# A change to a kernel

A Trainium2 kernel in raw Bass. Each change is traced through the code before it is run; then its result is given, and at the end why.

## The inputs

The reference program's inputs, by name, type and shape:

~~~text
x: float32 [1250, 512]
src: int32 [40000]
dst: int32 [40000]
edge_weight: float32 [40000]
L0_gnn_W_self: float32 [512, 512]
L0_gnn_W_neigh: float32 [512, 512]
L0_gnn_bias: float32 [512]
L0_gnn_gamma: float32 [512]
L0_gnn_beta: float32 [512]
L0_mix_Wq: float32 [512, 512]
L0_mix_bq: float32 [512]
L0_mix_Wk: float32 [512, 512]
L0_mix_bk: float32 [512]
L0_mix_Wv: float32 [512, 512]
L0_mix_bv: float32 [512]
L0_mix_Wo: float32 [512, 512]
L0_mix_bo: float32 [512]
L0_mix_W1: float32 [512, 256]
L0_mix_b1: float32 [256]
L0_mix_W2: float32 [256, 512]
L0_mix_b2: float32 [512]
L0_mix_g1: float32 [512]
L0_mix_be1: float32 [512]
L0_mix_g2: float32 [512]
L0_mix_be2: float32 [512]
L0_ffn_Wg: float32 [512, 16]
L0_ffn_bg: float32 [16]
L0_ffn_We: float32 [16, 512, 512]
L0_ffn_be: float32 [16, 512]
L1_gnn_W_conv: float32 [512, 128]
L1_gnn_b_conv: float32 [128]
L1_gnn_W_lin: float32 [128, 512]
L1_gnn_b_lin: float32 [512]
L1_mix_Wq: float32 [512, 512]
L1_mix_bq: float32 [512]
L1_mix_Wk: float32 [512, 512]
L1_mix_bk: float32 [512]
L1_mix_Wv: float32 [512, 512]
L1_mix_bv: float32 [512]
L1_mix_Wo: float32 [512, 512]
L1_mix_bo: float32 [512]
L1_mix_temperature: float32 [1]
L1_ffn_ln_g: float32 [512]
L1_ffn_ln_b: float32 [512]
L1_ffn_w_r: float32 [8, 512]
L1_ffn_b_r: float32 [8]
L1_ffn_W1: float32 [8, 512, 2048]
L1_ffn_b1: float32 [8, 2048]
L1_ffn_W2: float32 [8, 2048, 512]
L1_ffn_b2: float32 [8, 512]
~~~

## The kernel

This version passes the check below. Parts that the changes do not touch are left out, as marked.

~~~python
import math
from contextlib import ExitStack, contextmanager
import concourse.bass as bass
from concourse import mybir
ALU = mybir.AluOpType
ACT = mybir.ActivationFunctionType
F32 = mybir.dt.float32
F32R = mybir.dt.float32r
I32 = mybir.dt.int32
U32 = mybir.dt.uint32
BF16 = mybir.dt.bfloat16
AX_X = mybir.AxisListType.X
P = 128
D = 512
KD = D // P
NODES = 1250
NT = 125
T = NODES // NT
# ... lines 19 to 23 left out
BUCKET = 32
NB = -(-NODES // BUCKET)
# ... lines 26 to 31 left out
DST = NB * BUCKET
# ... lines 33 to 38 left out
EXPERTS = 8
DFF = 2048
GCN = 128
SLOT_TILES = (2 * NODES + EXPERTS * (P - 1)) // P
class Steps:
    def __init__(self, engine, semaphore):
        self.engine, self.semaphore = engine, semaphore
        self.before, self.done, self.round, self.per_round = 0, 0, None, 0
# ... lines 47 to 50 left out
    def step(self, instruction):
        instruction.then_inc(self.semaphore, 1)
        self.done += 1
    def settle(self):
        self.engine.wait_ge(self.semaphore, self.count())
    def link(self, instruction):
        self.step(instruction)
        self.settle()
    @contextmanager
    def rounds(self, n, per_round):
        self.before, self.done = self.before + self.done, 0
# ... lines 62 to 65 left out
        self.before, self.done, self.round = self.before + n * per_round, 0, None
def staggered(steps, per_round, first, second, third, n=T, ways=2):
# ... lines 68 to 98 left out
def column(a, t):
    return a[0:NT, t:t + 1] if isinstance(t, int) else a[0:NT, bass.ds(t, 1)]
# ... lines 101 to 104 left out
class Memory:
# ... lines 106 to 117 left out
    def clear(self):
        first = self.numbers[0]
        for i, number in enumerate(self.numbers):
            if i + 1 == len(self.numbers) or self.numbers[i + 1] != number + 1:
                self.nc.gpsimd.sem_clear(range(first, number + 1))
                first = self.numbers[min(i + 1, len(self.numbers) - 1)]
# ... lines 124 to 164 left out
class Positions:
# ... lines 166 to 170 left out
        self.chosen = flat[:, 2 * half:2 * half + NB * SECTION].rearrange("p (j b e) -> p j b e", j=BANKS, b=NB)
# ... lines 172 to 180 left out
        self.before, self.ones = m.sb("before_h", [P, P], BF16), m.sb("ones_h", [P, P], BF16)
# ... lines 182 to 186 left out
        self.groups, self.groups_i, self.first, self.last = (
            m.sb("groups", [NB, 1]), m.sb("groups_i", [NB, 1], I32), m.sb("first", [NB, 1]), m.sb("last", [NB, 1]))
# ... lines 189 to 207 left out
    def constants(self, nc, pool, g):
        s = self.s
        nc.gpsimd.memset(self.fill, -1.0).then_inc(s["made"], 1)
        nc.gpsimd.memset(self.ones[:], 1.0).then_inc(s["made"], 1)
        nc.gpsimd.memset(g.ones[:], 1.0).then_inc(s["made"], 1)
# ... lines 213 to 219 left out
        nc.gpsimd.memset(g.ident[:], 0.0).then_inc(s["made"], 1)
# ... lines 221 to 259 left out
    def bases(self, nc, dve, c, g):
# ... lines 261 to 274 left out
        v.tensor_tensor(self.base_h[:, 0, :], self.base, self.base_h[:, 1, :], ALU.subtract).then_inc(s["base_made"], 1)
# ... lines 276 to 305 left out
    def count(self, pe, g):
# ... lines 307 to 313 left out
        pe.matmul(self.ps_first, g.before[0:NB, 0:NB], self.groups[:], start=True, stop=True).then_inc(s["offset"], 1)
        pe.wait_ge(s["past_made"], 1)
        pe.matmul(self.ps_table, g.ones[0:NB, 0:1], self.past, start=True, stop=True).then_inc(s["tabled"], 1)
# ... lines 317 to 328 left out
        self.ones, self.ident = m.sb("ones", [P, P]), m.sb("ident", [P, P])
        self.before, self.iota = m.sb("before", [P, P]), m.sb("iota", [P, ONE_HOT])
        self.slots, self.gates = m.sb("slots", [P, 2, T], U32), m.sb("gates", [P, 2, T])
        self.from_slots, self.in_last = m.sb("from_slots", [P, 2, T], U32), m.sb("in_last", [P, T])
        self.dinv = m.sb("dinv", [P, T])
# ... lines 334 to 360 left out
def flow_attention(nc, A, g, arena):
    with ExitStack() as stack:
# ... lines 363 to 375 left out
        after = Cut(arena[:, 2 * T * DST + T * D:])
# ... lines 377 to 385 left out
        banks = m.psum("banks", [P, 8, D])
# ... lines 387 to 401 left out
        def _(sp):
# ... lines 403 to 413 left out
            sp.dma_start(g.slot_rows.rearrange("(n p) d -> p n d", p=P),
                         positions.zeros[:].unsqueeze(1).broadcast_to([P, g.slot_tiles, D])).then_inc(positions.s["zeroed"], 16)
            sp.dma_start(g.slot_out.rearrange("(n p) d -> p n d", p=P),
                         positions.zeros[:].unsqueeze(1).broadcast_to([P, SLOT_TILES + 1, D])).then_inc(positions.s["zeroed"], 16)
# ... lines 418 to 436 left out
        def _(dve):
# ... lines 438 to 480 left out
            dve.wait_ge(s["q_ready"], T)
            dve.wait_ge(s["k_ready"], T)
# ... lines 483 to 549 left out
        def _(act):
# ... lines 551 to 553 left out
            def copy_turned(done, ready, used, t, u):
                act.wait_ge(done, t + 3)
# ... lines 556 to 587 left out
            def gelu(t, u):
                act.wait_ge(s["h_done"], t + 3)
                act.wait_ge(s["f_done"], t + 1)
                nc.scalar.activation(hidden[:, u, 0, :], ps_a[:, 0:NT], ACT.Gelu, bias=b1[:, 0:1]).then_inc(s["h_ready"], 1)
                nc.scalar.activation(hidden[:, u, 1, :], ps_b[:, 0:NT], ACT.Gelu, bias=b1[:, 1:2]).then_inc(s["h_ready"], 1)
# ... lines 593 to 596 left out
        def _(pe):
            for n in ("turned_out", "v_done", "scaled_used", "w_used", "d_turned", "d_done", "f_turned", "h_done", "f_done"):
                pe.sem_inc(s[n], 2)
            pe.sem_inc(s["q_out"], 1)
            pe.sem_inc(s["k_out"], 1)
            pe.sem_inc(s["v_out"], 1)
            pe.sem_inc(s["d_out"], 1)
            pe.sem_inc(s["f_out"], 1)
            pe.sem_inc(s["h_ready"], 2)
# ... lines 606 to 608 left out
            ones = g.ones[0:NT, :]
            def turn(ready, done, source):
                def f(t, u):
# ... lines 612 to 615 left out
                    last.then_inc(done, 1)
# ... lines 617 to 626 left out
            def add_sums(t, u):
                pe.wait_ge(s["q_ready"], t + 1)
                pe.matmul(ps_q, ones, tile(q, t), start=is_tile(t, 0), stop=is_tile(t, T - 1))
                pe.wait_ge(s["k_ready"], t + 1)
# ... lines 631 to 656 left out
            def add_scaled(t, u):
# ... lines 658 to 661 left out
                if is_tile(t, T - 1):
                    pe.wait_ge(s["scaled_used"], T + 2)
                    pe.sem_inc(s["sums2_done"], 1)
# ... lines 665 to 668 left out
            def products(t, u):
# ... lines 670 to 676 left out
                if is_tile(t, T - 1):
                    pe.wait_ge(s["w_used"], T + 2)
                    pe.sem_inc(s["kv_done"], 1)
# ... lines 680 to 693 left out
            def ff_up(t, u):
                pe.wait_ge(s["f_ready"], t + 1)
                pe.wait_ge(s["h_ready"], t * 2 + 2)
# ... lines 697 to 701 left out
            def ff_down(t, u):
                pe.wait_ge(s["h_ready"], t * 2 + 4)
# ... lines 704 to 708 left out
            pe.wait_ge(s["h_ready"], T * 2 + 2)
            for t in range(SIDE[1], T):
                side(t)
def adjacency(nc, A, g, x, arena):
    BUFS = 4
    POOL_LOW = 1
    with ExitStack() as stack:
# ... lines 716 to 723 left out
        loaded, columns_made, rows_made, scaled, low_scaled, used, added, chain, arrived = (m.sem(n) for n in (
# ... lines 725 to 731 left out
        def over_columns(t, n, f):
            s = t * CHUNKS + (CHUNKS - n)
            part = edges[:, s:s + n, f] if isinstance(s, int) else edges[:, bass.ds(s, n), f]
            return part.unsqueeze(2).broadcast_to([P, n, P])
        @block.sync
        def _(sp):
# ... lines 738 to 740 left out
            late = 2 * T * DST + T * D
# ... lines 742 to 746 left out
        def _(pool):
            pool.wait_ge(loaded, 16)
            def build_rows(t, u):
# ... lines 750 to 752 left out
                last.then_inc(rows_made, 1)
# ... lines 754 to 759 left out
        def _(dve):
# ... lines 761 to 769 left out
            def add(t, u):
                at = dve.value_load(g.group_offset[0:1, t:t + 1] if isinstance(t, int)
                                    else g.group_offset[0:1, bass.ds(t, 1)], min_val=0, max_val=DST - BUCKET)
                dve.wait_ge(used, t + (BUFS + 1))
                dve.wait_ge(added, t + BUFS)
                part = totals[:, :, :, bass.ds(at, BUCKET)]
# ... lines 776 to 778 left out
            for b in range(T):
                own = weights[0:NT, b, b * NT:(b + 1) * NT]
                last = v.tensor_tensor(own, own, g.ident[0:NT, 0:NT], ALU.add)
# ... lines 782 to 784 left out
        def _(act):
            act.wait_ge(loaded, 16)
            def scale(t, u):
                act.wait_ge(rows_made, t + 1)
# ... lines 789 to 796 left out
        def _(pe):
            pe.sem_inc(used, BUFS)
            pe.sem_inc(added, BUFS)
            def product(t, u):
                pe.wait_ge(columns_made, t + 1)
                pe.wait_ge(added, t + 1)
                pe.wait_ge(rows_made, t + 1)
# ... lines 804 to 816 left out
class Experts:
    def __init__(self, nc, A, stack, arena):
# ... lines 819 to 821 left out
        self.b1, self.turned = m.sb("b1", [P, EXPERTS * FT]), m.sb("turned", [P, KD, P])
        self.ends, self.low_end = m.sb("ends", [P, EXPERTS], I32), m.sb("low_end", [P, 1], I32)
# ... lines 824 to 827 left out
    def load(self, sp, e, u):
        up, down = (w[e] if isinstance(e, int) else w[bass.ds(e, 1)].squeeze(0) for w in (self.up, self.down))
# ... lines 830 to 834 left out
ROOT_SEED = float(0x5F3759DF)
# ... lines 836 to 843 left out
class Scalars:
    def __init__(self, m, name):
        self.stats, self.both = m.sb(name + "_stats", [P, 2, 6]), m.sb(name + "_both", [P, T, 2])
# ... lines 847 to 870 left out
    def take_twice(self, v, c, x, t):
        self.moments(v, c, x, t)
        c.step(v.tensor_scalar(self.value[0:NT, 0:1], self.both[0:NT, t, 1:2], LN_EPS, None, ALU.add))
        c.link(v.tensor_scalar(self.value[0:NT, 1:2], self.both[0:NT, t, 1:2], 1.0 + LN_EPS, LN_EPS * LN_EPS, ALU.mult, ALU.add))
        inverse_square_root(v, c, self.roots[0:NT, t, :], self.value[0:NT, :], self.half_i[0:NT, :], self.y[0:NT, :], self.off[0:NT, :])
    def lifted(self, v, t):
        return v.tensor_scalar(column(self.lift, t), self.mean(t), -1.0, self.rstd(t), ALU.mult, ALU.mult)
# ... lines 878 to 885 left out
def scatter_rows(nc, g, choices):
    for i in choices:
        n, t = divmod(i, T)
        nc.gpsimd.indirect_dma_start(
            g.slot_rows, bass.IndirectOffsetOnAxis(ap=g.slots[0:NT, n, t:t + 1], axis=0),
# ... lines 891 to 893 left out
        last = nc.scalar.activation(out[:, k, :], turned[:, k, :], ACT.Identity, bias=x.ln_b[:, k:k + 1], scale=x.ln_g[:, k:k + 1])
    return last
def nodes(nc, A, g, x, arena, weights, counts, h):
    with ExitStack() as stack:
        m = Memory(nc, stack, "no_")
        def at(first, *shape):
            size = math.prod(shape)
            part = arena[:, first:first + size]
# ... lines 902 to 904 left out
        late = 2 * T * DST + T * D
        expert, gamma = at(late, KD, D), at(late, D)
        gate_w, gate_t = at(late + 2 * D, D), at(late + 3 * D, KD, EXPERTS_0)
        early = T * DST
# ... lines 909 to 911 left out
        sums = m.sb("sums", [P, 2 * DST])
        in_sum = sums[:].rearrange("p (m n) -> p m n", m=2)
        conv = sums[:, 0:T * GCN].rearrange("p (t n) -> p t n", t=T)
        agg_t = sums[:, T * GCN:T * GCN + NODES]
# ... lines 916 to 922 stand in the diff
        be = x.turned[:].rearrange("p k n -> p (k n)")
        in_degree, degree, positive, guess, root_y, root_off = (
            m.sb(n, [P, T]) for n in ("in_degree", "degree", "positive", "guess", "root_y", "root_off"))
        half_i = m.sb("half_i", [P, T], I32)
# ... lines 927 to 933 left out
        logits, equal, place, chosen, slot, _, *pick = small
        router, router_b = m.sb("router", [P, KD, EXPERTS]), m.sb("router_b", [P, EXPERTS])
        top = [m.sb("top_a", [P, T]), m.sb("top_b", [P, T])]
        least, odds = m.sb("least", [P, T]), m.sb("odds", [P, T])
        first_low, chosen_slot, gate_of = guess, (root_y, root_off), (degree, in_degree)
        in_tiles, ends, first_slot = (m.sb(n, [P, EXPERTS]) for n in ("in_tiles", "ends", "first_slot"))
        spare, last_tile = sums[:, 1200:1200 + 2 * T].rearrange("p (n t) -> p n t", n=2), total
        in_tiles_i, tile_expert = m.sb("in_tiles_i", [P, EXPERTS], I32), m.sb("tile_expert", [P, SLOT_TILES])
        n1 = Scalars(m, "n1")
        whole, shift = m.sb("whole", [P, T]), m.sb("shift", [P, T])
        banks = m.psum("banks", [P, 8, D])
# ... lines 945 to 952 stand in the diff
        block = stack.enter_context(nc.Block())
        def turn_bank(key):
            return banks[:, 4 + TURN[key] % 2, :]
        def y_bank(t):
            return banks[0:NT, (0, 7)[t % 2], :]
        @block.sync
        def _(sp):
# ... lines 960 to 968 left out
            load_matrix(sp, w_conv, A["L1_gnn_W_conv"], s["qkv_in"])
            for buffer, name in ((bq, "mix_bq"), (bk, "mix_bk"), (bv, "mix_bv"), (b_lin, "gnn_b_lin"), (bo, "mix_bo")):
                load_row(sp, buffer, A["L1_" + name], s["qkv_in"])
# ... lines 972 to 978 stand in the diff
                sp.dma_start(buffer[:], A["L1_ffn_" + name].rearrange("(k p) -> p k", p=P),
                             allow_slow_non_contiguous=True).then_inc(s["rest_in"], 16)
            sp.wait_ge(s["agg_done"], len(spans))
            x.load(sp, 0, 0)
            sp.wait_ge(s["rows_made"], T)
            sp.wait_ge(s["out_done"], T)
# ... lines 985 to 987 left out
        def _(pool):
            total = in_sum[r, 0, MID:]
# ... lines 990 to 994 left out
            total = in_sum[r, 1, :]
# ... lines 996 to 1006 left out
            pool.wait_ge(s["slots_ready"], 1)
            scatter_rows(nc, g, range(EARLY))
        @block.scalar
        def _(act):
            def evacuate(key, to, bank):
                n = TURN[key]
                act.wait_ge(s["turned_out"], n + 1)
                nc.scalar.copy(to, bank).then_inc(s["moved_out"], 1)
            evacuate(("gate_w", 0), gate_t, turn_bank(("gate_w", 0))[:, 0:KD * EXPERTS_0].rearrange("p (k e) -> p k e", k=KD))
            def ec_normal(t):
# ... lines 1017 to 1019 left out
                nc.scalar.activation(normed[r, t % 2, :], tile(g.x, t), ACT.Identity, bias=column(n1.lift, t),
# ... lines 1021 to 1029 left out
            act.wait_ge(s["dinv_spread"], 1)
            for i, span in enumerate(spans):
                nc.scalar.copy(agg_t[:, span], banks[:, 1 + i, 0:span.stop - span.start]).then_inc(s["dinv_moved"], 1)
# ... lines 1033 to 1041 left out
            act.wait_ge(s["comp_in"], 1)
            nc.scalar.activation(alloc[r], alloc[r], ACT.Sigmoid).then_inc(s["comp_ready"], 1)
            nc.scalar.activation(comp[r], comp[r], ACT.Exp).then_inc(s["comp_ready"], 1)
            def value_out(t):
                if t >= 2:
                    act.wait_ge(s["out_done"], t - 1)
                evacuate(("value", t), turned[:, t % 2, :], turn_bank(("value", t))[:, 0:KD * NT])
            def row_out(t):
                if t >= 2:
                    act.wait_ge(s["logits_done"], t - 1)
# ... lines 1052 to 1054 left out
            def lift(t):
                act.wait_ge(s["h_ready"], t + 1)
                nc.scalar.activation(tile(g.xn, t), tile(g.x, t), ACT.Identity, bias=column(shift, t),
                                     scale=n1.second(t)).then_inc(s["rows_made"], 1)
                nc.scalar.activation(tile(g.x, t), tile(g.x, t), ACT.Identity, bias=column(n1.lift, t),
                                     scale=column(whole, t)).then_inc(s["lifted"], 1)
# ... lines 1061 to 1068 left out
            act.wait_ge(s["odds_in"], 1)
            nc.scalar.activation(odds[r, :], odds[r, :], ACT.Exp).then_inc(s["odds2_ready"], 1)
            act.wait_ge(s["first_turned"], 1)
            turned_in(nc, x.turned, banks[:, 3, :].rearrange("p (k n) -> p k n", k=KD), x)
        @block.vector
        def _(dve):
            v = nc.vector
            c = Steps(dve, s["chain"])
            v.reduce_sum(in_sum[r, 0, 0:MID], counts[r, :, 0:MID].rearrange("p b n -> p n b"), AX_X).then_inc(s["summed"], 1)
            def degrees_in(i):
                part = in_degree[r, i * HALF_T:(i + 1) * HALF_T]
                dve.wait_ge(s["degrees"], i + 1)
                c.link(v.tensor_scalar(part, banks[r, (6, 3)[i], i * HALF_T:(i + 1) * HALF_T], 1.0, None, ALU.max))
# ... lines 1082 to 1084 left out
            def combine(t):
                dve.wait_ge(s["product_done"], t + 1)
                v.scalar_tensor_tensor(tile(g.x, t), banks[r, t % 3, :], column(in_degree, t), tile(g.x, t),
                                       ALU.mult, ALU.add).then_inc(s["taken"], 1)
                dve.wait_ge(s["taken"], t + 1)
                n1.take(v, c, tile(g.x, t), t)
                c.link(v.scalar_tensor_tensor(tile(g.x, t), tile(g.x, t), n1.mean(t), gamma[r], ALU.subtract, ALU.mult))
                c.link(v.scalar_tensor_tensor(tile(g.x, t), tile(g.x, t), n1.rstd(t), tile(h, t), ALU.mult, ALU.add))
                n1.take(v, c, tile(g.x, t), t)
# ... lines 1094 to 1101 stand in the diff
                c.link(v.tensor_tensor(g.dinv[r, :], guess[r, :], positive[r, :], ALU.mult))
            for t in range(T):
# ... lines 1104 to 1111 stand in the diff
            c.link(v.scalar_tensor_tensor(logit[:], logit[:], 1.0 / NODES, gate_b[:], ALU.mult, ALU.add))
            v.tensor_scalar(spread, g.ones[er, :], logit[:, 0:1], None, ALU.mult).then_inc(s["logits"], 1)
            dve.wait_ge(s["scored"], 1)
            scores = banks[:, 6, 0:EXPERTS_0]
# ... lines 1116 to 1121 stand in the diff
            c.link(v.tensor_scalar(top0[:], top0[:], total[:, 0:1], None, ALU.mult))
            dve.wait_ge(s["tail_in"], 16 * 5)
            c.link(v.reciprocal(temperature[:], temperature[:]))
            dve.wait_ge(s["qkv_in"], 16 * 10)
            v.tensor_scalar(conv_spread, g.ones[:], b_conv[:, 0:1], None, ALU.mult).then_inc(s["spread_ready"], 1)
            c.link(v.tensor_tensor(b_lin, b_lin, bo, ALU.add))
# ... lines 1128 to 1134 stand in the diff
                dve.wait_ge(s["y_taken"], t + 1)
                c.link(v.scalar_tensor_tensor(tile(g.x, t), both[r, :], top0[r, 0:1], tile(g.x, t), ALU.mult, ALU.add))
                n1.take(v, c, tile(g.x, t), t)
                if t >= 2:
                    dve.wait_ge(s["turned_out"], TURN["ln", t - 2] + 1)
                    dve.wait_ge(s["pooled"], 2 * t - 3)
                v.tensor_scalar(normed[r, t % 2, :], tile(g.x, t), n1.mean(t), n1.rstd(t), ALU.subtract,
                                ALU.mult).then_inc(s["ln_ready"], 1)
            def add_biases(t):
                for name, bank, bias, to in (("q", 1, bq, qw[r, t % 2, :]), ("k", 2, bk, kw[r, t % 2, :]),
                                             ("v", 3, bv, tile(g.xn, t))):
                    dve.wait_ge(s[name + "_done"], t + 1)
                    v.tensor_tensor(to, banks[r, bank, :], bias[r], ALU.add).then_inc(s[name + "_out"], 1)
                dve.wait_ge(s["conv_done"], t + 1)
                v.tensor_scalar(conv[r, t, :], banks[r, 6, 0:GCN], column(g.dinv, t), None, ALU.mult).then_inc(s["conv_out"], 1)
            def dots(t):
                u = t % 2
                dve.wait_ge(s["q_ready"], t + 1)
                c.step(v.reduce_sum(tile(q_sum, t), heads(qw[r, u, :]), AX_X))
                dve.wait_ge(s["k_ready"], t + 1)
                c.step(v.reduce_sum(tile(k_sum, t), heads(kw[r, u, :]), AX_X))
# ... lines 1156 to 1164 left out
            dve.wait_ge(s["dinv_moved"], len(spans))
            def aggregated(i):
                dve.wait_ge(s["agg_done"], i + 1)
                span = spans[i]
                v.tensor_tensor(agg_t[:, span], agg_t[:, span], banks[:, 1 + i, 0:span.stop - span.start],
                                ALU.mult).then_inc(s["agg_out"], 1)
# ... lines 1171 to 1182 left out
            v.tensor_tensor(comp[r], comp[r], comp[r], ALU.subtract).then_inc(s["comp_in"], 1)
            dve.wait_ge(s["comp_ready"], 2)
            c.link(v.reciprocal(tmp[r], comp[r]))
            c.link(v.tensor_tensor(comp[r], comp[r], tmp[r], ALU.mult))
            c.link(v.scalar_tensor_tensor(scale[r], comp[r], float(D), qk[r], ALU.mult, ALU.mult))
            c.link(v.tensor_tensor(scale[r], scale[r], sink[r], ALU.mult))
            c.link(v.tensor_tensor(scale[r], scale[r], alloc[r], ALU.mult))
            def value(t):
                if t >= 2:
                    dve.wait_ge(s["turned_out"], TURN["value", t - 2] + 1)
                v.tensor_tensor(heads(scaled[r, t % 2, :]), heads(tile(g.xn, t)), over_head(tile(scale, t)),
                                ALU.mult).then_inc(s["value_ready"], 1)
            def out(t):
                dve.wait_ge(s["out_done"], t + 1)
                dve.wait_ge(s["pooled"], 2 * t + 2)
                v.tensor_tensor(tile(g.x, t), tile(g.x, t), y_bank(t), ALU.add).then_inc(s["out_taken"], 1)
                dve.wait_ge(s["out_taken"], t + 1)
                n1.take_twice(v, c, tile(g.x, t), t)
                c.step(n1.lifted(v, t))
                c.step(v.tensor_scalar(column(whole, t), n1.rstd(t), 1.0, None, ALU.add))
                c.link(v.tensor_scalar(column(shift, t), n1.mean(t), -1.0, n1.second(t), ALU.mult, ALU.mult))
                dve.sem_inc(s["h_ready"], 1)
# ... lines 1205 to 1207 left out
            for i in range(len(spans)):
                aggregated(i)
            for t in range(T):
# ... lines 1211 to 1217 stand in the diff
                                   router_b[r, :].unsqueeze(1).broadcast_to(all_), ALU.add))
            numbers = g.iota[r, 0:EXPERTS].unsqueeze(1).broadcast_to(all_)
            for n in range(2):
                c.link(v.tensor_reduce(top[n][r, :], logits[r], AX_X, ALU.max))
                c.link(v.tensor_tensor(equal[r], logits[r], top[n][r, :].unsqueeze(2).broadcast_to(all_), ALU.is_equal))
                c.link(v.scalar_tensor_tensor(place[r], equal[r], -float(EXPERTS), numbers, ALU.mult, ALU.add))
                c.link(v.tensor_reduce(least[r, :], place[r], AX_X, ALU.min))
                c.link(v.tensor_tensor(pick[n][r], place[r], least[r, :].unsqueeze(2).broadcast_to(all_), ALU.is_equal))
                if n == 0:
# ... lines 1227 to 1237 stand in the diff
            c.link(v.tensor_tensor_scan(ends[:], g.ones[:, 0:EXPERTS], in_tiles[:], 0.0, ALU.mult, ALU.add))
# ... lines 1239 to 1246 stand in the diff
            for n, which in enumerate((ALU.min, ALU.max)):
                v.tensor_tensor(g.slots[r, n, :], chosen_slot[0][r, :], chosen_slot[1][r, :], which).then_inc(s["slots_ready"], 1)
            c.link(v.tensor_tensor(least[r, :], chosen_slot[0][r, :], chosen_slot[1][r, :], ALU.min))
            for t in range(T):
                v.tensor_scalar(marks[r, t, :], g.iota[r, 0:P], column(least, t), None, ALU.is_equal).then_inc(s["marked"], 1)
            c.link(v.tensor_tensor(first_low[r, :], chosen_slot[0][r, :], chosen_slot[1][r, :], ALU.is_lt))
            tiles = [P, SLOT_TILES, EXPERTS]
            c.link(v.tensor_tensor(past, ends[:].unsqueeze(1).broadcast_to(tiles),
                                   g.iota[:, 0:SLOT_TILES].unsqueeze(2).broadcast_to(tiles), ALU.is_le))
            c.link(v.reduce_sum(tile_expert[:], past, AX_X))
            c.link(v.tensor_scalar(tile_expert[:], tile_expert[:], float(EXPERTS - 1), None, ALU.min))
            c.link(v.tensor_copy(x.expert_of[:], tile_expert[:]))
            c.link(v.tensor_scalar(x.buffer_of[:], x.expert_of[:], 1, None, ALU.bitwise_and))
            for n, which in enumerate((ALU.min, ALU.max)):
                c.step(v.tensor_tensor(spare[r, n, :], chosen_slot[0][r, :], chosen_slot[1][r, :], which))
            c.settle()
            c.step(v.tensor_scalar(g.from_slots[r], spare[r], float(P), None, ALU.add))
            c.link(v.tensor_scalar(last_tile[:], ends[:, EXPERTS - 1:EXPERTS], -1.0, None, ALU.add))
            c.step(v.tensor_tensor(x.low_end[:], last_tile[:], ends[:, EXPERTS - 2:EXPERTS - 1], ALU.min))
            c.link(v.tensor_scalar(last_tile[:], last_tile[:], float(P), None, ALU.mult))
            c.link(v.tensor_scalar(g.in_last[r], spare[r, 1, :], last_tile[r, 0:1], None, ALU.subtract))
            dve.wait_ge(s["odds2_ready"], 1)
# ... lines 1269 to 1272 left out
            for n in range(2):
                c.step(v.tensor_tensor(chosen_slot[0][r, :], first_low[r, :], own[n], ALU.mult))
                c.link(v.scalar_tensor_tensor(chosen_slot[1][r, :], first_low[r, :], -1.0, own[1 - n], ALU.add, ALU.mult))
                c.link(v.tensor_tensor(g.gates[r, n, :], chosen_slot[0][r, :], chosen_slot[1][r, :], ALU.subtract))
        @block.tensor
        def _(pe):
# ... lines 1279 to 1283 left out
            def arrived(key):
                pe.wait_ge(s["moved_out"], TURN[key] + 1)
            def turn_tile(key, rows):
                bank = ring(key)
# ... lines 1288 to 1296 stand in the diff
                if t >= 3:
                    pe.wait_ge(s["taken"], t - 2)
                for b in range(T):
                    last = pe.matmul(banks[r, t % 3, :], counts[r, b, t * NT:(t + 1) * NT], g.xn[r, b, :],
# ... lines 1301 to 1305 left out
            def gate(t):
                arrived(("gate", t))
                for k in range(KD):
                    last = pe.matmul(banks[0:EXPERTS_0, 7, 0:NT], gate_t[:, k, :], h[:, t, k * NT:(k + 1) * NT],
# ... lines 1310 to 1312 left out
            for t in range(T):
                product(t)
                if t == 1:
                    pe.wait_ge(s["summed"], 1)
                    degrees(0, 6, range(HALF_T), s["degrees"])
                if t == 2:
                    pe.wait_ge(s["half_summed"], T - 1)
                    degrees(0, 3, range(HALF_T, T), s["degrees"])
                    bank = ring(("gate_w", 0))
                    for k in range(KD):
# ... lines 1323 to 1331 stand in the diff
                    gate(t - A_LAG - 1)
            for t in range(T - A_LAG, T):
                gate_turn(t)
                gate(t - 1)
            gate(T - 1)
# ... lines 1337 to 1355 stand in the diff
                pe.wait_ge(s["ln_ready"], t + 1)
                if t == 0:
                    pe.wait_ge(s["dinv_moved"], len(spans))
                turn_tile(("ln", t), normed[r, t % 2, :])
                arrived(("ln", t))
                for name, bank, matrix in (("q", 1, wq), ("k", 2, wk), ("v", 3, wv), ("conv", 6, w_conv)):
                    if t:
                        pe.wait_ge(s[name + "_out"], t)
                    elif name == "conv":
                        pe.wait_ge(s["row_ready"], 1)
                    for k in range(KD):
# ... lines 1367 to 1373 stand in the diff
                project(t)
                if t + 2 < T:
                    through_expert(t + 2)
            pe.wait_ge(s["q_out"], T)
# ... lines 1378 to 1380 left out
            for i, span in enumerate(spans):
                for b in range(T):
                    last = pe.matmul(banks[:, 1 + i, 0:span.stop - span.start], conv[r, b, :], weights[r, b, span],
                                     start=(b == 0), stop=(b == T - 1))
                last.then_inc(s["agg_done"], 1)
            def value_turn(t):
                pe.wait_ge(s["value_ready"], t + 1)
                turn_tile(("value", t), scaled[r, t % 2, :])
            def output(t):
                arrived(("value", t))
                pe.wait_ge(s["agg_out"], t // KD + 1)
                if t >= 2:
                    pe.wait_ge(s["out_taken"], t - 1)
                for k in range(KD):
                    pe.matmul(y_bank(t), turned[:, t % 2, k * NT:(k + 1) * NT], wo[:, k, :], start=(k == 0), stop=False)
                pe.matmul(y_bank(t), agg_t[:, t * NT:(t + 1) * NT], w_lin, start=False, stop=True).then_inc(s["out_done"], 1)
            def score(t):
                arrived(("row", t))
                for k in range(KD):
                    last = pe.matmul(banks[r, 6, t * EXPERTS:(t + 1) * EXPERTS], turned_row[:, t % 2, k * NT:(k + 1) * NT],
                                     router[:, k, :], start=(k == 0), stop=(k == KD - 1))
                last.then_inc(s["logits_done"], 1)
# ... lines 1403 to 1408 left out
            for t in range(T):
# ... lines 1410 to 1413 left out
                pe.wait_ge(s["rows_made"], t + 1)
                turn_tile(("row", t), tile(g.xn, t))
                if t:
                    score(t - 1)
# ... lines 1418 to 1426 stand in the diff
                        pe.wait_ge(s["marked"], t + 1)
                    last = pe.matmul(banks[:, 3, k * P:(k + 1) * P], g.xn[r, t, k * P:(k + 1) * P], marks[r, t, :],
                                     start=(t == 0), stop=(t == T - 1))
            last.then_inc(s["first_turned"], 1)
def expert_tiles(nc, A, g, x):
    with ExitStack() as stack:
# ... lines 1433 to 1435 left out
        b2, marks = m.sb("b2", [P, EXPERTS, D]), m.sb("marks", [P, T, P])
# ... lines 1437 to 1439 left out
        names = ("weights_ready rows_loaded rows_turned rows_ready up_done hidden_ready tiles_done y_out y_stored finished low_done low_scaled low_added b2_in"
                 " all_done high_scaled high_added marked marks_turned marks_ready last_done summed out_stored")
# ... lines 1442 to 1447 left out
        def entry(engine, table, t, most):
            return engine.value_load(table[0:1, bass.ds(t, 1)], min_val=0, max_val=most)
        def last_end(engine):
            return engine.value_load(x.ends[0:1, EXPERTS - 1:EXPERTS], min_val=0, max_val=SLOT_TILES)
# ... lines 1452 to 1458 left out
        def _(sp):
# ... lines 1460 to 1462 left out
            with sp.Fori(0, EXPERTS // 2 - 1) as j:
                for u in range(2):
                    last_tile = sp.value_load(x.ends[0:1, bass.ds(j * 2 + u, 1)], min_val=0, max_val=SLOT_TILES)
# ... lines 1466 to 1472 left out
        def _(pool):
            def announce(e):
                for part in ("up", "down"):
                    pool.wait_ge(x.loaded[e % 2, part], 16 * (e // 2 + 1))
                    pool.sem_inc(s["weights_ready"], 1)
            announce(0)
            scatter_rows(nc, g, range(EARLY, 2 * T))
            for e in range(1, EXPERTS):
                announce(e)
            pool.wait_ge(s["weights_ready"], 2 * EXPERTS)
# ... lines 1483 to 1485 left out
            pool.sem_inc(s["low_done"], 1)
            pool.wait_ge(s["low_done"], 1)
            for t in range(T):
                nc.gpsimd.indirect_dma_start(
                    g.xn[0:NT, t, :], None, g.slot_out,
                    bass.IndirectOffsetOnAxis(ap=g.from_slots[0:NT, 0, t:t + 1], axis=0)).then_inc(g.low_gathered[t], 16)
# ... lines 1492 to 1499 left out
            pool.sem_inc(s["all_done"], 1)
            pool.wait_ge(s["all_done"], 1)
            for t in range(T):
                nc.gpsimd.indirect_dma_start(
                    g.xn[0:NT, t, :], None, g.slot_out,
                    bass.IndirectOffsetOnAxis(ap=g.from_slots[0:NT, 1, t:t + 1], axis=0)).then_inc(g.gathered[t], 16)
# ... lines 1506 to 1513 left out
        def _(dve):
# ... lines 1515 to 1521 left out
            for t in range(T):
                nc.vector.tensor_scalar(marks[0:NT, t, :], g.iota[0:NT, 0:P], g.in_last[0:NT, t:t + 1], g.gates[0:NT, 1, t:t + 1],
                                        ALU.is_equal, ALU.mult).then_inc(s["marked"], 1)
            dve.wait_ge(s["b2_in"], 16)
            with used_tiles(dve) as t:
                e = entry(dve, x.expert_of, t, EXPERTS - 1)
# ... lines 1528 to 1530 left out
                nc.vector.tensor_tensor(y[:], ps_y[:], b2[:, bass.ds(e, 1), :].squeeze(1), ALU.add).then_inc(s["y_out"], 1)
# ... lines 1532 to 1537 left out
        def _(act):
            def load_rows(t):
                act.dma_start(rows_in[:], in_rows[bass.ds(t, 1)].squeeze(0)).then_inc(s["rows_loaded"], 16)
            with used_tiles(act) as t:
                e = entry(act, x.expert_of, t, EXPERTS - 1)
                act.wait_ge(s["y_out"], t + 1)
                act.dma_start(out_rows[bass.ds(t, 1)].squeeze(0), y[:]).then_inc(s["y_stored"], 16)
                act.wait_ge(s["tiles_done"], t + 1)
                for f in range(FC):
                    act.wait_ge(s["up_done"], t * FC + (f + 1))
                    for i in range(KD):
                        last = nc.scalar.activation(hidden_t[:, f * KD + i, :], ps_h[:, f % 2, i, :],
                                                    ACT.Gelu, bias=x.b1[:, bass.ds(e * FT + (f * KD + i), 1)])
# ... lines 1551 to 1555 left out
            for n, first in enumerate(range(0, T, KD)):
                act.wait_ge(s["marks_turned"], n + 1)
                size = min(KD, T - first) * NT
                nc.scalar.copy(turned_marks[:, first * NT:first * NT + size], mark_bank(n)[:, 0:size]).then_inc(s["marks_ready"], 1)
            act.wait_ge(s["y_stored"], last_end(act) * 16)
            act.sem_inc(s["finished"], 1)
            act.wait_ge(s["rows_loaded"], last_end(act) * 16 + 16)
            act.sem_inc(s["finished"], 1)
            act.wait_ge(s["finished"], 2)
        @block.tensor
        def _(pe):
            pe.sem_inc(s["hidden_ready"], 2)
            pe.sem_inc(s["tiles_done"], 1)
            def turn_rows(t):
                pe.wait_ge(s["rows_loaded"], t * 16 + 16)
                for k in range(KD):
                    last = pe.transpose(ps_t[:, k * P:(k + 1) * P], rows_in[:, k * P:(k + 1) * P], g.ident[:])
                last.then_inc(s["rows_turned"], 1)
            for n, amount in (("rows_loaded", 16), ("rows_turned", 1), ("rows_ready", 1)):
                pe.sem_inc(s[n], amount)
            with used_tiles(pe) as t:
                e = entry(pe, x.expert_of, t, EXPERTS - 1)
# ... lines 1578 to 1592 left out
                for f in range(FC):
# ... lines 1594 to 1596 left out
                    for i in range(f * KD, (f + 1) * KD):
                        last = pe.matmul(ps_y[:], hidden_t[:, i, :],
                                         x.weights[:, bass.ds(buffer * (2 * HALF) + (HALF + i * D), D)],
                                         start=(i == 0), stop=(i == FT - 1))
                last.then_inc(s["tiles_done"], 1)
            pe.wait_ge(s["marked"], T)
            pe.wait_ge(s["rows_ready"], last_end(pe) + 1)
            for n, first in enumerate(range(0, T, KD)):
                for i in range(min(KD, T - first)):
                    last = pe.transpose(mark_bank(n)[:, i * NT:(i + 1) * NT], marks[0:NT, first + i, :], g.ident[0:NT, 0:NT])
# ... lines 1607 to 1634 left out
    arrays, A = {}, {}
# ... lines 1636 to 1641 left out
        A[name] = nc.dram_tensor(name, a.shape, _mybir.dt.from_np(a.dtype), kind="ExternalInput").ap()
# ... lines 1643 to 1646 left out
~~~

## The check

Each version is built for the chip and then run in the instruction-level simulator with its race detector on. The run must end, and the outputs must be finite and agree with the reference within bounds. A version can fail by a data race, a semaphore race, a deadlock, NaN or inf, wrong values, a read of memory that it has not written, or a refusal by the build. The simulator fills memory that was never written with NaN and refuses most reads of bytes that still belong to an earlier tile.

## Change 1, to the kernel above

~~~diff
--- before.py
+++ after.py
@@ -916,7 +916,9 @@
         spans = [slice(i * KD * NT, min((i + 1) * KD * NT, NODES)) for i in range(-(-T // KD))]
         past = sums[:, 800:800 + SLOT_TILES * EXPERTS].rearrange("p (s e) -> p s e", e=EXPERTS)
         marks = sums[:, 2 * DST - T * P:].rearrange("p (t n) -> p t n", t=T)
-        before_tile = sums[:, 1100:1100 + (T + 1) * EXPERTS].rearrange("p (t e) -> p t e", e=EXPERTS)
+        up_to = sums[:, 1016:1016 + EXPERTS * T].rearrange("p (e t) -> p e t", e=EXPERTS)
+        same_expert = sums[:, 1096:1096 + EXPERTS * T].rearrange("p (e t) -> p e t", e=EXPERTS)
+        before_less_all = sums[:, 2 * DST - T * P:2 * DST - T * P + NT]
         normed, turned = m.sb("normed", [P, 2, D]), m.sb("turned", [P, 2, KD * NT])
         qw, kw, both = m.sb("qw", [P, 2, D]), m.sb("kw", [P, 2, D]), m.sb("both", [P, D])
         scaled, turned_row, b1_rows, conv_spread = kw, qw, both[:, 0:P], both[:, P:2 * P]
@@ -945,8 +947,8 @@
         names = ("own_in qkv_in rest_in tail_in half_summed weight_summed summed degrees weight_degrees product_done taken "
                  "ec_ready ec_normed turned_out moved_out gate_done logits scored shifted_ready chosen fetched odds_ready gate_ready "
                  "spread_ready row_done row_ready y_done y_taken ln_ready pooled q_done k_done v_done conv_done q_out k_out v_out conv_out "
-                 "q_ready k_ready dotted comp_in comp_ready dinv_spread dinv_moved agg_done agg_out value_ready out_done out_taken h_ready lifted rows_made "
-                 "logits_done picked counted odds_in odds2_ready slots_ready marked first_turned "
+                 "q_ready k_ready dotted comp_in comp_ready expert_in0 expert_in1 expert_in2 expert_in3 roots_ready dinv_spread dinv_moved agg_done agg_out value_ready out_done out_taken h_ready lifted rows_made "
+                 "logits_done order_ready picked counted odds_in odds2_ready slots_ready marked first_turned "
                  "chain")
         s = {n: m.sem(n) for n in names.split()}
         r = slice(0, NT)
@@ -972,7 +974,8 @@
             sp.dma_start(w_lin, A["L1_gnn_W_lin"]).then_inc(s["qkv_in"], 16)
             sp.wait_ge(s["chosen"], 1)
             e = sp.value_load(best[0:1, 0:1], min_val=0, max_val=EXPERTS_0 - 1)
-            sp.dma_start(expert, A["L0_ffn_We"][bass.ds(e, 1)].squeeze(0).rearrange("(k p) n -> p k n", p=P)).then_inc(s["fetched"], 16)
+            for k in range(KD):
+                sp.dma_start(expert[:, k, :], A["L0_ffn_We"][bass.ds(e, 1)].squeeze(0)[k * P:(k + 1) * P, :]).then_inc(s[f"expert_in{k}"], 16)
             sp.dma_start(be, A["L0_ffn_be"][bass.ds(e, 1)].squeeze(0).partition_broadcast(P)).then_inc(s["fetched"], 16)
             load_matrix(sp, wo, A["L1_mix_Wo"], s["rest_in"])
             for buffer, name in ((x.ln_g, "ln_g"), (x.ln_b, "ln_b")):
@@ -1094,8 +1097,8 @@
                 n1.lifted(v, t).then_inc(s["ec_ready"], 1)
             def inverse_root():
                 dve.wait_ge(s["weight_degrees"], 1)
-                c.link(v.tensor_scalar(positive[r, :], banks[r, 6, 0:T], 0.0, None, ALU.is_gt))
-                c.link(v.tensor_tensor(degree[r, :], banks[r, 6, 0:T], positive[r, :], ALU.mult))
+                c.link(v.tensor_scalar(positive[r, :], banks[r, 3, T:2 * T], 0.0, None, ALU.is_gt))
+                c.link(v.tensor_tensor(degree[r, :], banks[r, 3, T:2 * T], positive[r, :], ALU.mult))
                 c.link(v.tensor_tensor(degree[r, :], degree[r, :], positive[r, :], ALU.subtract))
                 c.link(v.tensor_scalar(degree[r, :], degree[r, :], 1.0, None, ALU.add))
                 inverse_square_root(v, c, guess[r, :], degree[r, :], half_i[r, :], root_y[r, :], root_off[r, :])
@@ -1104,8 +1107,6 @@
                 if t == HALF_T:
                     degrees_in(1)
                 combine(t)
-                if t == 7:
-                    inverse_root()
             er = slice(0, EXPERTS_0)
             dve.wait_ge(s["gate_done"], 1)
             c.link(v.reduce_sum(logit[:], banks[er, 7, 0:NT], AX_X))
@@ -1116,6 +1117,8 @@
             c.link(v.max(top0[:], scores))
             v.max_index(best[:], top0[:], scores).then_inc(s["chosen"], 1)
             v.tensor_scalar(shifted[:], scores, top0[:, 0:1], None, ALU.subtract).then_inc(s["shifted_ready"], 1)
+            inverse_root()
+            dve.sem_inc(s["roots_ready"], 1)
             dve.wait_ge(s["odds_ready"], 1)
             c.link(v.reciprocal(total[:], total[:]))
             c.link(v.max(top0[:], odds0[:]))
@@ -1128,7 +1131,7 @@
             dve.wait_ge(s["row_done"], 1)
             v.tensor_tensor(b_lin, b_lin, banks[:, 6, :], ALU.add).then_inc(s["row_ready"], 1)
             dve.wait_ge(s["row_ready"], 1)
-            dve.wait_ge(s["fetched"], 32)
+            dve.wait_ge(s["fetched"], 16)
             def after_expert(t):
                 dve.wait_ge(s["y_done"], t + 1)
                 v.tensor_tensor(both[r, :], y_bank(t), be[r, :], ALU.add).then_inc(s["y_taken"], 1)
@@ -1211,7 +1214,11 @@
                 out(t)
                 if t + 3 < T:
                     value(t + 3)
-            c.step(v.memset(before_tile[:, 0, :], 0.0))
+            c.step(v.memset(same_expert[:], 1.0))
+            dve.wait_ge(s["out_done"], T)
+            v.tensor_tensor(before_less_all[r], g.before[r, r], g.ones[r, r], ALU.subtract).then_inc(s["order_ready"], 1)
+            c.settle()
+            c.step(v.memset(same_expert[:, :, 0:1], 0.0))
             dve.wait_ge(s["logits_done"], T)
             all_ = [NT, T, EXPERTS]
             c.link(v.tensor_tensor(logits[r], banks[r, 6, 0:T * EXPERTS].rearrange("p (t e) -> p t e", t=T),
@@ -1227,11 +1234,11 @@
                     c.link(v.scalar_tensor_tensor(logits[r], pick[n][r], -3e38, logits[r], ALU.mult, ALU.add))
             v.tensor_tensor(chosen[r], pick[0][r], pick[1][r], ALU.add).then_inc(s["picked"], 1)
             v.tensor_tensor(odds[r, :], top[1][r, :], top[0][r, :], ALU.subtract).then_inc(s["odds_in"], 1)
-            dve.wait_ge(s["counted"], 2)
-            ps_counts = banks[:, 2, 0:2 * T * EXPERTS].rearrange("p (m t e) -> p m t e", m=2, t=T)
-            for t in range(T):
-                c.link(v.tensor_tensor(before_tile[:, t + 1, :], before_tile[:, t, :], ps_counts[:, 1, t, :], ALU.add))
-            c.link(v.tensor_scalar(in_tiles[:], before_tile[:, T, :], float(P - 1), None, ALU.add))
+            dve.wait_ge(s["counted"], 1)
+            before_counts = banks[:, 2, 0:T * EXPERTS].rearrange("p (t e) -> p t e", t=T)
+            c.link(v.tensor_tensor_scan(up_to.rearrange("p e t -> p (e t)"), same_expert.rearrange("p e t -> p (e t)"),
+                                        banks[:, 2, T * EXPERTS:2 * T * EXPERTS], 0.0, ALU.mult, ALU.add))
+            c.link(v.tensor_scalar(in_tiles[:], up_to[:, :, T - 1], float(P - 1), None, ALU.add))
             c.link(v.tensor_copy(in_tiles_i[:], in_tiles[:]))
             c.link(v.tensor_scalar(in_tiles_i[:], in_tiles_i[:], 7, None, ALU.logical_shift_right))
             c.link(v.tensor_copy(in_tiles[:], in_tiles_i[:]))
@@ -1239,8 +1246,9 @@
             c.step(v.tensor_copy(x.ends[:], ends[:]))
             c.link(v.tensor_tensor(first_slot[:], ends[:], in_tiles[:], ALU.subtract))
             c.link(v.tensor_scalar(first_slot[:], first_slot[:], float(P), None, ALU.mult))
-            c.link(v.tensor_tensor(slot[r], before_tile[r, 0:T, :], first_slot[r, :].unsqueeze(1).broadcast_to(all_), ALU.add))
-            c.link(v.tensor_tensor(slot[r], slot[r], ps_counts[r, 0], ALU.add))
+            c.link(v.tensor_tensor(slot[r], up_to[r].rearrange("p e t -> p t e"), first_slot[r, :].unsqueeze(1).broadcast_to(all_), ALU.add))
+            dve.wait_ge(s["counted"], 2)
+            c.link(v.tensor_tensor(slot[r], slot[r], before_counts[r], ALU.add))
             for n in range(2):
                 c.link(v.tensor_tensor(place[r], slot[r], pick[n][r], ALU.mult))
                 c.link(v.reduce_sum(chosen_slot[n][r, :], place[r], AX_X))
@@ -1288,9 +1296,9 @@
                 for k in range(KD):
                     last = pe.transpose(bank[:, k * NT:(k + 1) * NT], rows[:, k * P:(k + 1) * P], g.ident[r, r])
                 last.then_inc(s["turned_out"], 1)
-            def degrees(n, bank, tiles, done):
+            def degrees(n, bank, tiles, done, first=0):
                 for t in tiles:
-                    last = pe.matmul(banks[r, bank, t:t + 1], in_sum[r, n, t * NT:(t + 1) * NT], g.ones[r, 0:1],
+                    last = pe.matmul(banks[r, bank, first + t:first + t + 1], in_sum[r, n, t * NT:(t + 1) * NT], g.ones[r, 0:1],
                                      start=True, stop=True)
                 last.then_inc(done, 1)
             def product(t):
@@ -1323,9 +1331,9 @@
                         last = pe.transpose(bank[:, k * EXPERTS_0:(k + 1) * EXPERTS_0], gate_w[0:EXPERTS_0, k * P:(k + 1) * P],
                                             g.ident[0:EXPERTS_0, 0:EXPERTS_0])
                     last.then_inc(s["turned_out"], 1)
-                if t == 6:
+                if t == 8:
                     pe.wait_ge(s["weight_summed"], T - 1)
-                    degrees(1, 6, range(T), s["weight_degrees"])
+                    degrees(1, 3, range(T), s["weight_degrees"], T)
                 if t >= A_LAG:
                     gate_turn(t - A_LAG)
                 if t > A_LAG:
@@ -1337,19 +1345,22 @@
             pe.wait_ge(s["logits"], 1)
             pe.matmul(banks[:, 6, 0:EXPERTS_0], spread, g.ident[0:EXPERTS_0, 0:EXPERTS_0], start=True,
                       stop=True).then_inc(s["scored"], 1)
-            for t in range(T):
-                last = pe.matmul(banks[:, 1 + t // KD, t % KD * NT:(t % KD + 1) * NT], column(g.dinv, t).broadcast_to([NT, P]),
-                                 g.ident[r, r], start=True, stop=True)
-            last.then_inc(s["dinv_spread"], 1)
             pe.wait_ge(s["tail_in"], 16 * 5)
             pe.transpose(ring(("b1", 0))[:, 0:P], b1_rows, g.ident[:]).then_inc(s["turned_out"], 1)
             pe.wait_ge(s["qkv_in"], 16 * 10)
             pe.wait_ge(s["spread_ready"], 1)
             pe.matmul(banks[:, 6, :], conv_spread, w_lin, start=True, stop=True).then_inc(s["row_done"], 1)
+            pe.wait_ge(s["roots_ready"], 1)
+            for t in range(T):
+                last = pe.matmul(banks[:, 1 + t // KD, t % KD * NT:(t % KD + 1) * NT], column(g.dinv, t).broadcast_to([NT, P]),
+                                 g.ident[r, r], start=True, stop=True)
+            last.then_inc(s["dinv_spread"], 1)
             def through_expert(t):
                 if t >= 2:
                     pe.wait_ge(s["y_taken"], t - 1)
                 for k in range(KD):
+                    if t == 0:
+                        pe.wait_ge(s[f"expert_in{k}"], 16)
                     last = pe.matmul(y_bank(t), h[:, t, k * NT:(k + 1) * NT], expert[:, k, :], start=(k == 0), stop=(k == KD - 1))
                 last.then_inc(s["y_done"], 1)
             def project(t):
@@ -1367,7 +1378,6 @@
                         last = pe.matmul(banks[r, bank, 0:GCN] if name == "conv" else banks[r, bank, :],
                                          turned[:, t % 2, k * NT:(k + 1) * NT], matrix[:, k, :], start=(k == 0), stop=(k == KD - 1))
                     last.then_inc(s[name + "_done"], 1)
-            pe.wait_ge(s["fetched"], 32)
             through_expert(0)
             through_expert(1)
             for t in range(T):
@@ -1418,9 +1428,11 @@
             score(T - 1)
             pe.wait_ge(s["picked"], 1)
             picked = chosen[r].rearrange("p t e -> p (t e)")
+            by_expert = chosen[r].rearrange("p t e -> p e t")
             half_n = T * EXPERTS
-            pe.matmul(banks[r, 2, 0:half_n], g.before[r, r], picked, start=True, stop=True).then_inc(s["counted"], 1)
-            pe.matmul(banks[:, 2, half_n:2 * half_n], g.ones[r, :], picked, start=True, stop=True).then_inc(s["counted"], 1)
+            pe.wait_ge(s["order_ready"], 1)
+            pe.matmul(banks[:, 2, half_n:2 * half_n], g.ones[r, :], by_expert, start=True, stop=True).then_inc(s["counted"], 1)
+            pe.matmul(banks[r, 2, 0:half_n], before_less_all[r], picked, start=True, stop=True).then_inc(s["counted"], 1)
             for k in range(KD):
                 for t in range(T):
                     if k == 0:
~~~

### Trace

1. The diff, hunk by hunk:
- `before_tile` goes; `up_to` (sums 1016:1096), `same_expert` (1096:1176) and `before_less_all` (1280:1405) come.
- New semaphores `expert_in0..3`, `roots_ready`, `order_ready`.
- SP loads the expert as four DMAs, one semaphore each; `be` alone is on `fetched`.
- `inverse_root` reads bank 3, columns 10:20, instead of bank 6, and moves after `shifted`; `roots_ready` follows.
- DVE waits `fetched` 16 instead of 32.
- DVE builds `same_expert` and `before_less_all` after the `out` loop.
- The running sum becomes one scan after `counted` 1; `counted` 2 is waited later.
- `slot` is formed from `up_to` and `before_counts`.
- `degrees` gains `first`; the weight degrees move to t == 8, bank 3.
- The `dinv` spread moves after the row matmul, behind `roots_ready`; `through_expert(0)` waits per k; `fetched` 32 goes on PE.
- The two count matmuls swap order, one with `by_expert`, one with `before_less_all`.

2. Do the new parts of `sums` overlap live data? DST = 40·32 = 1280 and SLOT_TILES = 3516 // 128 = 27, so `past` is 800:1016, `spare` 1200:1220, `marks` 1280:2560, `conv` 0:1280, `agg_t` 1280:2530. `up_to` and `same_expert` lie in `conv`, which PE last reads in the aggregate matmuls; each `aggregated(i)` waits `agg_done` i + 1, ahead of the memset. `before_less_all` lies in `agg_t`, which `output(t)` reads; `dve.wait_ge(s["out_done"], T)` stands before the write. `marks` overwrites it only after DVE has passed `counted` 2. These reuses are ordered by printed lines. The `small` tiles are placed in left-out lines.

3. Are the new values right? The scan has the form already used for `ends`: in0 times state plus in1. `same_expert` is 1 except at t = 0 of each expert, where it is 0; the first memset is settled before the second. For expert 0, counts c0, c1, ... give c0, c0+c1, ...; column 10 starts expert 1 afresh. The result is inclusive, and `up_to[:, :, 9]` is the total. The matmul with `before - ones` gives earlier rows of the tile minus the whole tile, so adding the inclusive sum leaves the earlier tiles plus earlier rows. The arithmetic agrees with the removed form. All 128 partitions are written by `g.ones[r, :]`, so the full-partition scan reads no unwritten row.

4. Are the operands legal? The scan has one PSUM input and one SBUF input, which the Trainium skill's PSUM page permits. `by_expert` is a [125, 8, 10] strided moving operand against an 80-column output; 80 elements match 80. Whether the builder compares ranks is not shown, so a small doubt remains.

5. Is the weight-degree bank safe? At t == 2 PE writes bank 3 columns 5:10, read by `degrees_in(1)` before `combine(5)`. At t == 8, `product(8)` waits `taken` 6, which follows that linked read. PE then writes columns 10:20; the product banks are 0, 1, 2, turns 4 and 5, gate 7. `inverse_root` waits `weight_degrees`. The spread writes banks 1 to 3 only after `roots_ready`, a DVE increment behind the last `c.link`. Nothing collides there.

6. Can the moved spread deadlock? PE now needs `spread_ready` before the spread, and DVE reaches it past `odds_ready`, which ACT supplies. ACT's `dinv_spread` wait is printed, while its exponential is in left-out lines on one side or the other. If it precedes, the chain runs: scored, shifted, odds, spread, row, roots, `dinv_spread`. No printed line makes a cycle.

7. Is every expert byte waited for? At t == 0, k = 0..3 wait 16 on their own semaphores, each with a single DMA. Later trips are on the same engine after these. DVE reads only `be`, the one DMA now on `fetched`, so 16 is its full count. This closes.

8. Does `counted` 1 suffice for the scan? PE issues

`pe.matmul(banks[:, 2, half_n:2 * half_n], ... by_expert ...).then_inc(s["counted"], 1)`
`pe.matmul(banks[r, 2, 0:half_n], before_less_all[r], picked, ...).then_inc(s["counted"], 1)`

with no wait between. When the first completes, `counted` = 1 and DVE passes `dve.wait_ge(s["counted"], 1)`; its scan then reads `banks[:, 2, 80:160]`. The second matmul is writing bank 2, columns 0:80, partitions 0 to 124. Columns differ, so no bytes are shared, and the data in 80:160 is final.

The bank, however, is the same: 512 fp32 make one 2 KiB bank, and both ranges lie in index 2. Partitions 0–124 span all four quadrants, as does the scan. The Trainium skill's PSUM page states that a TensorE write and a VectorE access to the same bank and quadrant must be ordered, disjoint columns included, and that the hardware does not arbitrate.

9. Does anything else order that pair? The second matmul's inputs are `before_less_all`, covered by `order_ready` before both matmuls, and `chosen`, covered by `picked`. It waits for nothing DVE does after the scan. DVE waits `counted` 2 only before adding `before_counts`, several linked operations later. The removed `dve.wait_ge(s["counted"], 2)` was what put both matmuls ahead of the first read of the bank. So the scan and the second matmul are unordered.

10. Are the semaphore waits themselves sound? `counted` has one incrementing engine, and matmuls complete in program order by the TensorE page, so 1 means the first and 2 means both. No ambiguous increment arises.

11. Weighing: layout, arithmetic, expert loads and the bank 3 move close on printed lines. The left-out ACT order and the operand rank are only possibilities. The unordered bank 2 pair is explicit in the printed lines and holds on every run of the program order. The forecast is a race report: a PSUM bank conflict between the scan's read and the second count matmul's write.

Verdict before the run: it fails with a data race (chance of passing: 12 in 100).

### Result

The version failed with a data race.

~~~text
PsumBankConflict: PSUM bank conflict (core 0): DVE READ(no_banks) and the earlier PE WRITE(no_banks) both use PSUM bank 2, partitions 0-31, and nothing orders them: the earlier instruction is PE instruction #3065 and engine DVE is only synchronized with PE instructions through #3064.
Prior Instruction I-10585 :  PE Matmult out=[dt.float32@no_banks_set+1024:[[4096, 125], [1, 80]]] in=[dt.float32@no_small3_set:[[80, 125], [1, 80]], dt.float32@no_sums_set+1280:[[2560, 125], [1, 125]]] start_tensor_calc=True stop_tensor_calc=True tile_size=(128, 128) tile_position=(0, 0)  update:S[no_counted]++1
Current Instruction I-9631 : DVE TensorScalarPtr wait:S[no_counted]>=1 out=[dt.float32@no_sums_set+1016:[[2560, 128], [1, 80]]] in=[dt.float32@no_sums_set+1096:[[2560, 128], [1, 80]], 0, dt.float32@no_banks_set+1104:[[4096, 128], [1, 80]]] op0=AluOpType.mult reverse0=False op1=AluOpType.add reverse1=False apply_transpose=False is_tensor_scalar_addr=False is_scalar_tensor_tensor=True is_tensor_tensor_scan=True negate_second_output=False  update:S[no_chain]++1
~~~

## Trying a fix

Step 8 found this. PE instruction #3065 is the `before_less_all` matmul writing bank 2 from `+1024`; the DVE scan reading `+1104` waits only for `counted` 1, hence #3064. The pair can take different banks: bank 1 keeps both waits and the early scan.

~~~diff
--- before.py
+++ after.py
@@ -1236,5 +1236,5 @@
             v.tensor_tensor(odds[r, :], top[1][r, :], top[0][r, :], ALU.subtract).then_inc(s["odds_in"], 1)
             dve.wait_ge(s["counted"], 1)
-            before_counts = banks[:, 2, 0:T * EXPERTS].rearrange("p (t e) -> p t e", t=T)
+            before_counts = banks[:, 1, 0:T * EXPERTS].rearrange("p (t e) -> p t e", t=T)
             c.link(v.tensor_tensor_scan(up_to.rearrange("p e t -> p (e t)"), same_expert.rearrange("p e t -> p (e t)"),
                                         banks[:, 2, T * EXPERTS:2 * T * EXPERTS], 0.0, ALU.mult, ALU.add))
@@ -1433,5 +1433,5 @@
             pe.wait_ge(s["order_ready"], 1)
             pe.matmul(banks[:, 2, half_n:2 * half_n], g.ones[r, :], by_expert, start=True, stop=True).then_inc(s["counted"], 1)
-            pe.matmul(banks[r, 2, 0:half_n], before_less_all[r], picked, start=True, stop=True).then_inc(s["counted"], 1)
+            pe.matmul(banks[r, 1, 0:half_n], before_less_all[r], picked, start=True, stop=True).then_inc(s["counted"], 1)
             for k in range(KD):
                 for t in range(T):
~~~

The scan reads bank 2 while PE writes bank 1, and `before_counts` is read after `counted` 2. The last printed reader of bank 1 is `aggregated(0)`, which PE passes through its `agg_out` waits in `output`; later printed matmuls use banks 0, 3, 6, 7 and the turn banks. A left-out user of bank 1, or a fault after the scan that the race hid, is the remaining risk, and a small one. Chance of passing: 89 in 100.

The patched version passed the check.

The pass confirms that the scan and the `before_less_all` matmul may stay unordered once they use different banks; the patched version was not run on a chip. The patch cures the fault, keeps both `counted` waits and gives up no part of the change. The forecast's list of later matmuls omits bank 2, which `banks[:, 2, half_n:2 * half_n]` still uses. Its left-out user of bank 1 was a possibility, and the check reported none.

## Why change 1 failed

The deciding rule is in the Trainium skill's PSUM page: a TensorE write and a VectorE access to one bank and quadrant must be ordered, even at disjoint columns. Before the change, `dve.wait_ge(s["counted"], 2)` held DVE's first read of the counts until both matmuls were done. That page says a real overlap raises `PSUM_COLLISION` and can return wrong data, so a chip is exposed too; this kernel on a chip is not run.

The trace in hindsight. The forecast was right. Step 8 decided it, and step 9 holds: no other wait orders the pair. Recounted, the `sums` ranges 1016:1096, 1096:1176 and 1280:1405 and the PSUM columns 0:80 and 80:160 agree with the code.

The patched version keeps the `by_expert` operand and passed, which settles step 4's doubt about rank for this check's build. The same pass settles step 6's doubt for the simulator: the left-out ACT order makes no deadlock there. Steps 2 and 6 rested partly on left-out lines, and said so.

To carry over. When a wait is lowered so that a PSUM reader starts early, check whether another engine's access that the wait no longer covers touches the same bank and quadrant as that read, even at other columns.
